# A change to a kernel

A Trainium2 kernel in raw Bass. Each change is traced through the code before it is run; then its result is given, and at the end why.

## The inputs

The reference program's inputs, by name, type and shape:

~~~text
x: float32 [4, 256, 256]
ctx_2048: float32 [4, 1601, 256]
mask_BxSx4224_bf0: bool [4, 256, 528]
L0_attn_w_qkv: float32 [768, 256]
L0_attn_w_out: float32 [256, 256]
L0_xattn_wq: float32 [256, 256]
L0_xattn_wk: float32 [256, 256]
L0_xattn_wv: float32 [256, 256]
L0_xattn_wo: float32 [256, 256]
L0_ffn_w_gate: float32 [1024, 256]
L0_ffn_w_up: float32 [1024, 256]
L0_ffn_w_down: float32 [256, 1024]
L1_attn_Wq: float32 [256, 2048]
L1_attn_Wkvc: float32 [256, 64]
L1_attn_Wkdec: float32 [64, 512]
L1_attn_Wvdec: float32 [64, 512]
L1_attn_Wqrope: float32 [256, 1024]
L1_attn_Wkrope: float32 [64, 256]
L1_attn_Wo: float32 [3072, 256]
L1_xattn_Wq: float32 [256, 256]
L1_xattn_Wg: float32 [256, 256]
L1_xattn_bg: float32 [256]
L1_xattn_Wkv: float32 [512, 256]
L1_xattn_Wo: float32 [256, 256]
L1_ffn_w_gate: float32 [256, 8]
L1_ffn_w1: float32 [8, 256, 512]
L1_ffn_w3: float32 [8, 256, 512]
L1_ffn_w2: float32 [8, 512, 256]
~~~

## The kernel

This version passes the check below. Parts that the changes do not touch are left out, as marked.

~~~python
import numpy as np
import concourse.bass as bass
from concourse import mybir
from contextlib import ExitStack
F32 = mybir.dt.float32
F32R = mybir.dt.float32r
BF16 = mybir.dt.bfloat16
U32 = mybir.dt.uint32
I32 = mybir.dt.int32
ACT = mybir.ActivationFunctionType
ALU = mybir.AluOpType
AX = mybir.AxisListType.X
P = 128
B, S, E = 4, 256, 256
KT = E // P
TPB = S // P
NT = B * TPB
# ... lines 18 to 36 left out
H1, KV1, HD, RD, LAT = 16, 4, 128, 64, 64
RH = RD // 2
SC1 = float(HD + RD) ** -0.5
PAIRS = H1 // 2
Z_EPS = 1e-6
DX = 16
HT = P // DX
NE, TOPK, FI = 8, 2, 512
CAP = 30.0
FM = FI // P
TOKENS = B * S
# ... lines 48 to 55 stand in the diff
def constants():
    c = np.zeros((P, C_N), np.float32)
    c[:, C_ID:C_ID + P] = np.eye(P)
    q, k = np.arange(P)[:, None], np.arange(P)[None, :]
    d0 = q - k
    d1 = (q % WIN) + WIN - k
    c[:, C_WMASK:C_WMASK + P] = np.where((d0 >= 0) & (d0 <= WIN), 0, NEG)
    c[:, C_WMASK + P:C_WMASK + 2 * P] = np.where((d1 >= 0) & (d1 <= WIN), 0, NEG)
    c[:, C_BLK:C_BLK + P] = (q // D0) == (k // D0)
    c[:, C_HM:C_HM + 8] = (np.arange(P)[:, None] // D0) == np.arange(8)[None, :]
    c[:, C_TRI:C_TRI + NE * NE] = (np.arange(NE)[None, :] < np.arange(NE)[:, None]).reshape(1, -1)
# ... lines 67 to 72 stand in the diff
    c[:, C_SIN:C_SIN + H1 * RH] = np.sin(ang).reshape(1, -1)
    return c
def causal_bias():
    d = np.where(np.arange(P)[:, None] >= np.arange(P)[None, :], 0, NEG)
    return np.concatenate([d, np.zeros((P, P)), d], 1).astype(np.float32)
def build(nc, d, xs, ys, out):
    with ExitStack() as ctx:
        def sb(name, shape, dt=F32):
            return ctx.enter_context(nc.sbuf_tensor(name, shape, dt))
# ... lines 82 to 92 left out
            def cut(self, *shape, dt=F32):
                n = int(np.prod(shape))
                words = -(-n // 2) if dt == BF16 else n
                assert self.at + words <= self.words, (self.at, words, self.words)
                v = arena[:, self.base + self.at:self.base + self.at + words]
                self.at += words
                if dt != F32:
                    v = v.bitcast(dt)
                names = " ".join("abcd"[:len(shape)])
                if len(shape) == 1:
                    return v
                return v.rearrange(f"p ({names}) -> p {names}", **dict(zip("abcd", shape)))
        PS = [ctx.enter_context(nc.psum_tensor(f"bank{i}", [P, 512], F32)) for i in range(8)]
        cst = sb("cst", [P, C_N])
        ident = cst[:, C_ID:C_ID + P]
        blk = cst[:, C_BLK:C_BLK + P]
        hmask = cst[:, C_HM:C_HM + 8]
        tri = cst[:, C_TRI:C_TRI + NE * NE].rearrange("p (a b) -> p a b", a=NE)
        ident16 = sb("ident16", [P, P], BF16)
        cbias = sb("cbias", [P, 3 * P], BF16)
# ... lines 113 to 119 stand in the diff
        mv = sb("mv", [P, 4, 2])
        rstd = sb("rstd", [P, 4])
        w_qkv = sb("w_qkv", [P, KT, 3 * E])
        w_x0 = sb("w_x0", [P, 4, KT, E])
        w_x1_split, = same_place(w_x1_split=5 * KT * E)
# ... lines 125 to 143 left out
        U2, U1, U3 = Region(0, N2), Region(N2, N1), Region(N2 + N1, N3)
        ctxT, ctxR = [None, None], [None, None]
        for n in (LO, HI):
            U1.start(n * SLOT)
            ctxT[n] = U1.cut(KT, CTX)
            ctxR[n] = U1.cut(CB, E + 2)
        U1.start(SLOT)
        vpad = U1.cut(2, 3, H0 * D0P)
# ... lines 152 to 158 stand in the diff
        w_qT = U1.cut(H1, E)
        w_qr_at = U1.at
        w_qr = U1.cut(KT, H1, RD)
        w_rot = U1.cut(H1, RH)
        U1.start(KT * H1 * P + PAIRS * E)
        w_qh = U1.cut(KT, H1, P)
        U1.start(w_qr_at)
        dx = [U1.cut(2, KT, S), U1.cut(2, KT, S)]
        w_f32 = U2.cut(3, 2 * FF)
        U2.start(0)
        w_oh = U2.cut(H1, E)
# ... lines 170 to 209 left out
        late = Region(NE * EXP_W, N2 + N1 + N3 - NE * EXP_W)
        eq = late.cut(2, 512)
        qf = late.cut(2, KT, S)
        eat = late.cut(2, KT, S)
        eav = late.cut(2, TPB, E)
        late.start(9984 - (NE * EXP_W - N2 - N1))
# ... lines 216 to 222 stand in the diff
        hT = late.cut(FM, P)
        yt = late.cut(2, E)
        late.start(router_at)
        rt = late.cut(NT, NE)
        rt2 = late.cut(NT, NE)
        wgt = late.cut(NT, NE)
        slots = late.cut(NT, NE)
        rtop = late.cut(NT)
        rsm = late.cut(NT)
        rsi = late.cut(NT)
        shi = late.cut(NT)
        ssm = late.cut(NT)
        w_lo, w_hi = late.cut(NT), late.cut(NT)
        rcmp = late.cut(TPB, NE, NE)
        rcm2 = late.cut(TPB, NE, NE)
        kept16 = late.cut(NT, NE, dt=BF16)
# ... lines 239 to 245 stand in the diff
        eskip = late.cut(NE)
        tcmp = late.cut(TILES, NE)
        tab = late.cut(2, TILES)
        table = late.cut(2, TILES, dt=I32)
        y_lo = arena[:, 0:NT * E].rearrange("p (t e) -> p t e", t=NT)
        y_hi = arena[:, NT * E:2 * NT * E].rearrange("p (t e) -> p t e", t=NT)
# ... lines 252 to 262 left out
        names = """ld_const ld_x ld_xrow ld_attn0 ld_x0 ld_x1 ld_ctxT ld_ctxR ld_ffn ld_lat ld_cbias ld_wq ld_wo ld_out
            const_set ln_var ln_rstd ln_done xT_raw xT_done
            a_q a_k0 a_k1v0 a_v12 a_q_sb a_k0_sb a_k1_sb a_v_sb a_s a_max a_exp a_rinv a_norm
            a_pt a_pt_even a_pt_odd a_o a_o_sb a_y ld_rest ld_wo0
            b_q b_k b_v hi_part lo_part c_Thi c_Tlo c_Rhi c_Rlo wk_split b_s b_max b_exp b_t b_pt_hi b_pt b_o b_o_sb b_ot b_ot_sb b_y
            x_k x_exp x_kf x_kf_hi x_kf_lo x_m1 x_m1_sb x_m1T x_m1T_sb x_kv x_kvbd
            w_abs w_sum w_scale w_round w_tern
            f_sc f_fac f_round f_q f_qT f_qT_sb f_gu f_sig f_h f_hsc f_hround f_hq f_hqT f_hqT_sb f_y
# ... lines 271 to 277 stand in the diff
        G = {n: sem(n) for n in names}
        y_got = ("y_got01", "y_got23", "y_got45", "y_got67")
        def r32(a):
            if a.dtype == F32R:
# ... lines 282 to 285 left out
            else:
                at -= N2
                t, rows = U1_split, N1
                if at % (N2 + N1 + N3) >= N1:
# ... lines 290 to 295 stand in the diff
        def _(sp):
            def load(dst, src, s):
                sp.dma_start(dst, src).then_inc(G[s], 16)
            load(xT[:, :, 0:S], d["xT"][:, :, 0:S], "ld_x")
            load(w_qkv[:, :, :], d["w_qkv"], "ld_attn0")
            load(cst[:, :], d["cst"], "ld_const")
            load(xT[:, :, S:B * S], d["xT"][:, :, S:B * S], "ld_rest")
            load(w_o0, d["w_o0"], "ld_wo0")
            load(x_row[:, :, :], d["x"].rearrange("(t p) e -> p t e", p=P), "ld_xrow")
            for n in range(4):
                load(w_x0[:, n, :, :], d[f"w_x0_{n}"], "ld_x0")
            def load_ctxT(b):
                load(ctxT[LO], d["ctxT"][b], "ld_ctxT")
            def load_ctxR(b):
                src = d["ctx"][b]
                load(ctxR[LO][:, 0:CB - 1, 0:E], src[0:(CB - 1) * P, :].rearrange("(t p) e -> p t e", p=P), "ld_ctxR")
                load(ctxR[LO][0:CLAST, CB - 1, 0:E], src[(CB - 1) * P:CTX, :], "ld_ctxR")
            load_ctxT(0)
            load_ctxR(0)
            for n in range(5):
                load(w_x1[:, n, :, :], d[f"w_x1_{n}"], "ld_x1")
            load(bg[:, :], d["bg"], "ld_x1")
            for n in range(3):
                load(w_f32[:, n, :], d[f"w_f{n}"], "ld_ffn")
            sp.wait_ge(G["const_set"], 6)
# ... lines 321 to 327 stand in the diff
            load(w_kd[:, :, :], d["w_kd"], "ld_lat")
            load(w_vd[:, :, :], d["w_vd"], "ld_lat")
            load(w_rt[:, :, :], d["w_rt"], "ld_lat")
            for b in range(1, B):
                sp.wait_ge(G["b_s"], 4 * TPB * b)
                sp.wait_ge(G["x_k"], CP * b)
                load_ctxT(b)
                sp.wait_ge(G["b_o"], TPB * b)
                sp.wait_ge(G["x_m1"], CP * b)
                load_ctxR(b)
            sp.wait_ge(G["w_tern"], 3)
            load(w_oh, d["w_oh"], "ld_wo")
            sp.wait_ge(G["b_o"], 2 * B)
            load(w_qT, d["w_qT"], "ld_wq")
            load(w_qr, d["w_qr"], "ld_wq")
            for n in range(NE):
                if n == 0:
                    sp.wait_ge(G["d_w"], NT)
                if (n + 1) * EXP_W > N2 >= n * EXP_W:
                    sp.wait_ge(G["d_y"], NT)
                    sp.wait_ge(G["d_o"], B * PAIRS)
                load(w_all[:, n, :], d["w_exp"][:, n, :], "ld_exp")
# ... lines 350 to 379 stand in the diff
            sp.wait_ge(G["ld_out"], 16 * NT)
        @block.gpsimd
        def _(pool):
            g = nc.gpsimd
            g.memset(vpad, 0.0).then_inc(G["const_set"], 1)
            g.memset(ones[:, :], 1.0).then_inc(G["const_set"], 1)
            g.memset(magic[:, :], MAGIC).then_inc(G["const_set"], 1)
            g.memset(mhalf[:, :], -0.5).then_inc(G["const_set"], 1)
            pool.wait_ge(G["const_set"], 2)
            g.tensor_scalar(r32(ctxR[LO][:, :, E:E + 2]), ones[:, 0:2 * CB].rearrange("p (t c) -> p t c", t=CB), 0.0, None, ALU.mult).then_inc(G["const_set"], 1)
            g.memset(zeros, 0.0).then_inc(G["const_set"], 1)
            pool.wait_ge(G["ld_const"], 16)
            g.tensor_copy(ident16[:, :], ident).then_inc(G["const_set"], 1)
            g.tensor_copy(wmask16, cst[:, C_WMASK:C_WMASK + 2 * P].rearrange("p (t k) -> p t k", t=2)).then_inc(G["const_set"], 1)
            pool.dma_start(cbias[:, :], d["cbias"]).then_inc(G["ld_cbias"], 16)
            steps = [0]
            def rstd_of(n):
                s = n % 4
                pool.wait_ge(G["ln_var"], n + 1)
                g.tensor_scalar(rstd[:, s:s + 1], mv[:, s, 1:2], LN_EPS, None, ALU.add).then_inc(G["pool_step"], 1)
# ... lines 400 to 402 left out
            for n in range(FILLS * B + 8):
                b, i = divmod(n, FILLS)
                if n < FILLS * B:
                    pool.wait_ge(G["a_rinv"], n + 1)
                    g.tensor_tensor(sm[:, n % 4, :, :], sm[:, n % 4, :, :],
                                    rinv[:, n % 8, :].unsqueeze(2).broadcast_to([P, 4, P]), ALU.mult).then_inc(G["a_norm"], 1)
                if i == 5 and b > 0:
                    for t in range(TPB):
                        rstd_of(2 * (b - 1) + t)
# ... lines 412 to 417 stand in the diff
                for n in range(CP * b, CP * (b + 1)):
                    words = 2 * E if n % CP < CP - 1 else E
                    pool.wait_ge(G["x_kf_hi"], n + 1)
                    low, high = r32(kf_lo[:, n % 3, 0:words]), r32(kf_hi[:, n % 2, 0:words])
                    g.tensor_tensor(low, kf_lo[:, n % 3, 0:words], high.bitcast(F32), ALU.subtract).then_inc(G["x_kf_lo"], 1)
                rstd_of(NT + 2 * b)
            rstd_of(2 * NT - 1)
            def rotate(dst, src, parts, heads, half):
                cos = cst[0:parts, C_COS:C_COS + heads * RH].rearrange("p (h r) -> p h r", h=heads)
                sin = cst[0:parts, C_SIN:C_SIN + heads * RH].rearrange("p (h r) -> p h r", h=heads)
                x1, x2 = src[:, :, 0:RH], src[:, :, RH:RD]
                o1, o2 = dst[:, :, 0:RH], dst[:, :, RH:RD]
                t = w_rot[0:parts, 0:heads, :]
                o, a1, b1, op = ((o1, x1, x2, ALU.subtract), (o2, x2, x1, ALU.add))[half]
# ... lines 432 to 445 left out
            def norm_p(p):
                for h in (2 * p, 2 * p + 1):
                    pool.wait_ge(G["d_rinv"], h + 1)
                    for j, (a, z) in enumerate(((0, 1), (1, 3))):
                        g.tensor_scalar(dp[:, h % 6, a:z, :], dp[:, h % 6, a:z, :], dri[:, h % 8, j:j + 1], 1.0,
                                        ALU.mult, ALU.mult).then_inc(G["d_norm"], 1)
# ... lines 452 to 459 left out
                rstd_of(3 * NT + 2 * (B - 1) + t)
            for b in range(B + 2):
                if b < B:
                    for t in range(TPB):
# ... lines 464 to 480 stand in the diff
        def _(act):
            a = nc.scalar
            act.wait_ge(G["const_set"], 8)
            def xT_copy(stage, b):
                n = stage * B + b
                act.wait_ge(G["xT_raw"], n + 1)
                a.activation(xT[:, :, b * S:(b + 1) * S], PS_xT[stage][:, :].rearrange("p (k t) -> p k t", k=KT),
                             ACT.Copy).then_inc(G["xT_done"], 1)
            def a_query(b):
                act.wait_ge(G["a_q"], b + 1)
                a.activation(qT[:, b % 2, :, :], PS[5][:, :].rearrange("p (k t) -> p k t", k=KT), ACT.Copy,
                             scale=float(D0) ** -0.5).then_inc(G["a_q_sb"], 1)
# ... lines 493 to 684 left out
            act.wait_ge(G["xT_done"], B + 1)
# ... lines 686 to 692 left out
            act.wait_ge(G["xT_done"], 2 * B)
            d_split_w(1)
            d_keys(0, 1)
            NP = B * PAIRS
            for p in range(NP + 4):
# ... lines 698 to 715 left out
                if 3 <= p < NP + 3:
                    act.wait_ge(G["d_o"], p - 2)
                    a.activation(doT[:, (p - 3) % DO_RING, :], PS[6][:, 0:S], ACT.Copy).then_inc(G["d_o_sb"], 1)
# ... lines 719 to 732 left out
            def r_tanh(b):
                act.wait_ge(G["r_log"], b + 1)
                a.activation(rt[:, 2 * b:2 * b + 2, :], PS[7][:, 0:TPB * NE].rearrange("p (t e) -> p t e", t=TPB), ACT.Tanh,
                             scale=1.0 / CAP).then_inc(G["r_act"], 1)
            def r_exp(b):
                act.wait_ge(G["r_v"], b + 1)
                a.activation(rt[:, 2 * b:2 * b + 2, :], rt2[:, 2 * b:2 * b + 2, :], ACT.Exp, scale=CAP).then_inc(G["r_exp"], 1)
            for b in range(B - 1):
                e_gate(b)
# ... lines 742 to 755 stand in the diff
                    act.wait_ge(G[f"m_st{slot}"], used)
                a.activation(yt[:, slot, :], PS[4][:, 0:E], ACT.Copy).then_inc(G["m_y_sb"], 1)
            def m_tokens(i, slot):
                act.wait_ge(G["m_xT"], i + 1)
                a.activation(xgT[:, slot, :, :], PS[5][:, 0:KT * P].rearrange("p (k t) -> p k t", k=KT),
                             ACT.Copy).then_inc(G["m_xT_sb"], 1)
            def m_step(i, h, slot, first=False, last=False, used=True):
                act.wait_ge(G["m_g"], i + 1)
                if not first:
                    act.wait_ge(G["m_h"], i)
                a.activation(sa, PS[0][:, :], ACT.Silu).then_inc(G["m_silu"], 1)
                if not last:
                    m_tokens(i + 1, 1 - slot)
                if not first:
                    m_rows(i - 1, 1 - slot, (h if slot else h - 1) * 16 if used else None)
# ... lines 771 to 781 left out
        def _(dve):
            v = nc.vector
            steps = [0]
            def link(ins):
                ins.then_inc(G["dve_step"], 1)
                steps[0] += 1
                dve.wait_ge(G["dve_step"], steps[0])
# ... lines 789 to 793 left out
            def ln_end(n):
                s, t = n % 4, n % NT
                dve.wait_ge(G["ln_rstd"], n + 1)
                v.tensor_scalar(x_row[:, t, :], res[:, s, :], mv[:, s, 0:1], rstd[:, s:s + 1], ALU.subtract,
                                ALU.mult).then_inc(G["ln_done"], 1)
            def add_rows(bank, at, t):
                return lambda o: v.tensor_tensor(o, PS[bank][:, at:at + E], x_row[:, t, :], ALU.add)
            dve.wait_ge(G["const_set"], 8)
            def a_keys0(b, g):
                dve.wait_ge(G["a_k0"], b + 1)
                v.tensor_tensor(kmask[:, b % 2, 0, 4 * g:4 * g + 4, :], PS[6][:, 0:S].unsqueeze(1).broadcast_to([P, 4, S]),
                                hmask[:, 4 * g:4 * g + 4].unsqueeze(2).broadcast_to([P, 4, S]), ALU.mult).then_inc(G["a_k0_sb"], 1)
# ... lines 806 to 830 left out
            def lo(out, src, high, s):
                v.tensor_tensor(r32(out), src, r32(high).bitcast(F32), ALU.subtract).then_inc(G[s], 1)
# ... lines 833 to 863 left out
            def b_out(u):
                dve.wait_ge(G["b_o"], u + 1)
                v.tensor_scalar(xo, PS[7][:, 0:E], bsum[:, 5:6], None, ALU.mult).then_inc(G["b_o_sb"], 1)
# ... lines 867 to 872 left out
            def f_quant(t):
                dve.wait_ge(G["f_round"], t + 1)
                v.tensor_scalar(fq[:, t, :], fr, MAGIC, QMAX, ALU.subtract, ALU.min).then_inc(G["f_q"], 1)
            def f_factors(a, z):
                dve.wait_ge(G["f_sc"], z)
                v.tensor_tensor(fs[:, a:z, 3:5], fs[:, a:z, 1:2].broadcast_to([P, z - a, 2]),
                                wsc[:, 0:2].unsqueeze(1).broadcast_to([P, z - a, 2]), ALU.mult).then_inc(G["f_fac"], 1)
# ... lines 880 to 886 left out
            def b_split_qk(b):
                dve.wait_ge(G["hi_part"], 3 * b + 1)
                v.scalar_tensor_tensor(out=r32(xq[LO]), in0=PS[0][:, :].rearrange("p (k t) -> p k t", k=KT), scalar=float(E) ** -0.5,
                                       in1=r32(xq[HI]).bitcast(F32), op0=ALU.mult, op1=ALU.subtract).then_inc(G["lo_part"], 1)
# ... lines 891 to 901 left out
            for b in range(B):
# ... lines 903 to 908 left out
                for c in range(CP):
# ... lines 910 to 914 left out
                    v.scalar_tensor_tensor(out=k1, in0=PS[KBANKS[c % 4]][:, 0:words], scalar=0.0,
                                           in1=k1, op0=ALU.max, op1=ALU.add).then_inc(G["x_kf"], 1)
# ... lines 917 to 934 left out
                for k in range(KT):
                    v.tensor_scalar(kvd[:, b, k, P:P + HT], hmask, m1[:, k, E:E + 1], None, ALU.mult).then_inc(G["dve_step"], 1)
                    steps[0] += 1
                v.tensor_tensor(kvd[:, b, :, 0:P], PS[6][:, 0:KT * P].rearrange("p (k e) -> p k e", k=KT),
                                blk.unsqueeze(1).broadcast_to([P, KT, P]), ALU.mult).then_inc(G["x_kvbd"], 1)
# ... lines 940 to 958 left out
            def f_hidden(t):
                j, i = t % 2, t
                for c in range(2):
                    dve.wait_ge(G["f_sig"], 2 * t + c + 1)
                    dve.wait_ge(G["f_gu"], 4 * t + 2 * c + 2)
                    v.tensor_tensor(hh[:, j, c * 512:(c + 1) * 512], sg[:, c, :], PS[2 + 2 * c][:, :], ALU.mult).then_inc(G["f_h"], 1)
# ... lines 965 to 969 left out
                v.tensor_tensor(fh[:, j, 3:4], fh[:, j, 2:3], fs[:, i, 4:5], ALU.mult).then_inc(G["f_hsc"], 1)
                v.tensor_tensor(fh[:, j, 4:5], fh[:, j, 1:2], wsc[:, 2:3], ALU.mult).then_inc(G["dve_step"], 1)
                steps[0] += 1
            def f_hidden_quant(t):
                j = t % 2
                dve.wait_ge(G["f_hround"], t + 1)
                v.tensor_scalar(hq[:, j, :], hr, MAGIC, QMAX, ALU.subtract, ALU.min).then_inc(G["f_hq"], 1)
# ... lines 977 to 1018 left out
            NP = B * PAIRS
# ... lines 1020 to 1044 left out
                        ln_end(3 * NT + 2 * (b - 1) + t)
            d_ln(NT - 2)
            d_ln(NT - 1)
            for t in range(TPB):
                ln_end(3 * NT + 2 * (B - 1) + t)
# ... lines 1050 to 1058 stand in the diff
                link(v.tensor_reduce(rtop[:, at], rt[:, at, :], AX, ALU.max))
                v.tensor_tensor(rt2[:, at, :], rt[:, at, :], each(rtop, at), ALU.subtract).then_inc(G["r_v"], 1)
            def each(x, at):
                return x[:, at].unsqueeze(2).broadcast_to([P, TPB, NE])
            def r_choose(b):
                at = slice(2 * b, 2 * b + 2)
                dve.wait_ge(G["r_exp"], b + 1)
                link(v.tensor_reduce(rsm[:, at], rt[:, at, :], AX, ALU.add))
                link(v.reciprocal(rsi[:, at], rsm[:, at]))
                link(v.tensor_tensor(wgt[:, at, :], rt[:, at, :], each(rsi, at), ALU.mult))
                other = wgt[:, at, :].unsqueeze(2).broadcast_to([P, TPB, NE, NE])
                own = wgt[:, at, :].unsqueeze(3).broadcast_to([P, TPB, NE, NE])
                link(v.tensor_tensor(rcm2, other, own, ALU.is_equal))
                link(v.tensor_tensor(rcm2, rcm2, tri.unsqueeze(1).broadcast_to([P, TPB, NE, NE]), ALU.mult))
                link(v.tensor_tensor(rcmp, other, own, ALU.is_gt))
                link(v.tensor_tensor(rcmp, rcmp, rcm2, ALU.add))
                link(v.tensor_reduce(rt2[:, at, :], rcmp, AX, ALU.add))
                link(v.tensor_scalar(rt2[:, at, :], rt2[:, at, :], float(TOPK), None, ALU.is_lt))
                v.tensor_copy(kept16[:, at, :], rt2[:, at, :]).then_inc(G["r_kept"], 1)
                link(v.tensor_tensor(wgt[:, at, :], wgt[:, at, :], rt2[:, at, :], ALU.mult))
            def r_place(b):
                at = slice(2 * b, 2 * b + 2)
                dve.wait_ge(G["r_count"], b + 1)
                first = cst[:, C_EROW:C_EROW + NE].unsqueeze(1).broadcast_to([P, TPB, NE])
                link(v.tensor_tensor(slots[:, at, :], PS[7][:, TPB * NE:2 * TPB * NE].rearrange("p (t e) -> p t e", t=TPB),
                                     first, ALU.add))
                link(v.tensor_tensor(slots[:, at, :], slots[:, at, :], rt2[:, at, :], ALU.mult))
                pair_rows(tok_rows, at, "r_rows")
# ... lines 1087 to 1094 left out
            v.tensor_scalar(before16, cbias[:, 0:P], 0.0, None, ALU.is_lt).then_inc(G["r_set"], 1)
            v.tensor_copy(ones16, ones[:, :]).then_inc(G["r_set"], 1)
            def e_ln(b):
                dve.wait_ge(G["e_y"], b + 1)
                for t in range(TPB):
                    ln_begin(4 * NT + 2 * b + t, add_rows(3, t * E, 2 * b + t))
            def e_features(b):
# ... lines 1102 to 1104 left out
                v.scalar_tensor_tensor(out=qf[:, s, :, :].rearrange("p k t -> p (k t)"), in0=PS[4 + s][:, :], scalar=0.0,
                                       in1=eq[:, s, :], op0=ALU.max, op1=ALU.add).then_inc(G["e_qf"], 1)
            def e_divide(b):
                dve.wait_ge(G["e_nd"], 2 * b + 2)
                parts = lambda t: PS[t][:, 0:KT * (P + HT)].rearrange("p (f c) -> p f c", f=KT)
                for t in range(TPB):
                    ins = v.tensor_scalar(eri[:, t, :].rearrange("p (f h) -> p f h", f=KT), parts(t)[:, :, P:P + HT],
                                          Z_EPS, None, ALU.add)
# ... lines 1113 to 1117 left out
                for t in range(TPB):
                    v.tensor_tensor(eav[:, b % 2, t, :].rearrange("p (f h d) -> p f h d", f=KT, h=HT),
                                    parts(t)[:, :, 0:P].rearrange("p f (h d) -> p f h d", h=HT),
                                    eri[:, t, :].rearrange("p (f h) -> p f h", f=KT).unsqueeze(3).broadcast_to([P, KT, HT, DX]),
                                    ALU.mult).then_inc(G["e_av"], 1)
            def e_gated(b):
                dve.wait_ge(G["e_avT"], b + 1)
# ... lines 1125 to 1135 stand in the diff
                    e_gated(b)
# ... lines 1137 to 1148 stand in the diff
            link(v.tensor_tensor(ecmp, count.unsqueeze(2).broadcast_to([P, NE, NE]),
                                 thr.unsqueeze(1).broadcast_to([P, NE, NE]), ALU.is_gt))
            link(v.tensor_reduce(etiles, ecmp, AX, ALU.add))
            link(v.tensor_tensor(ecm2, tri, etiles.unsqueeze(1).broadcast_to([P, NE, NE]), ALU.mult))
            link(v.tensor_reduce(eends, ecm2, AX, ALU.add))
            link(v.tensor_tensor(eends, eends, etiles, ALU.add))
            link(v.tensor_scalar(eskip, etiles, -float(P), float(TOKENS), ALU.mult, ALU.add))
            link(v.tensor_tensor(tcmp, tile_no.unsqueeze(2).broadcast_to([P, TILES, NE]),
                                 eends.unsqueeze(1).broadcast_to([P, TILES, NE]), ALU.is_ge))
            link(v.tensor_reduce(tab[:, 0, :], tcmp, AX, ALU.add))
            link(v.tensor_tensor(tcmp, tcmp, eskip.unsqueeze(1).broadcast_to([P, TILES, NE]), ALU.mult))
            link(v.tensor_reduce(tab[:, 1, :], tcmp, AX, ALU.add))
            link(v.scalar_tensor_tensor(out=tab[:, 1, :], in0=tile_no, scalar=float(P), in1=tab[:, 1, :], op0=ALU.mult, op1=ALU.add))
# ... lines 1162 to 1173 stand in the diff
                v.tensor_tensor(hs, sa, PS[1][:, :], ALU.mult).then_inc(G["m_h"], 1)
            def m_hiddenT(i):
                dve.wait_ge(G["m_hT"], i + 1)
                v.tensor_copy(hT, PS[2][:, :].rearrange("p (m t) -> p m t", m=FM)).then_inc(G["m_hT_sb"], 1)
            m_hidden(0)
            with dve.Fori(0, TILES - 1) as i:
                m_hiddenT(i)
                m_hidden(i + 1)
# ... lines 1182 to 1188 stand in the diff
                                                  op0=ALU.mult, op1=ALU.add)
                return add
            for t in range(NT + 1):
                if t < NT:
                    ln_begin(5 * NT + t, add_experts(t))
# ... lines 1194 to 1196 left out
        def _(pe):
# ... lines 1198 to 1203 left out
            def to_xT(stage, b):
                pe.wait_ge(G["ln_done"], (0, 2, 3, 4)[stage] * NT + 2 * b + 2)
                for k in range(KT):
                    for t in range(TPB):
                        ins = mm(PS_xT[stage][:, k * S + t * P:k * S + (t + 1) * P], x_row[:, 2 * b + t, k * P:(k + 1) * P],
                                 ident, is_transpose=True)
                ins.then_inc(G["xT_raw"], 1)
            pe.wait_ge(G["const_set"], 8)
# ... lines 1212 to 1274 left out
            def a_project_out(b):
# ... lines 1276 to 1279 left out
                else:
                    pe.wait_ge(G["xT_done"], b)
                last = H0 * D0P // P - 1
# ... lines 1283 to 1324 left out
            def b_project_qk(b):
                seq = lambda k: xT[:, k, b * S:(b + 1) * S]
                pe.wait_ge(G["xT_done"], b + 1)
# ... lines 1328 to 1403 left out
            def x_keys(b):
                wk = lambda k: [w_x1[:, 0, k, :], wk_hi[:, k, :]]
                def key_fill(c):
                    if c < 2:
                        if b > 0:
                            pe.wait_ge(G["b_pt"], 8 * b)
                        else:
                            pe.wait_ge(*((G["xT_done"], B) if c else (G["a_pt_odd"], FILLS * B // 2)))
# ... lines 1412 to 1457 left out
            def f_transpose(b):
# ... lines 1459 to 1461 left out
                else:
                    pe.wait_ge(*((G["f_qT_sb"], b) if b < 3 else (G["xT_done"], B + b - 2)))
# ... lines 1464 to 1482 left out
            pe.wait_ge(G["const_set"], 9)
# ... lines 1484 to 1547 left out
            def d_latent(b):
                seq = lambda k: xT[:, k, b * S:(b + 1) * S]
                pe.wait_ge(G["xT_done"], B + b + 1)
# ... lines 1551 to 1581 left out
            def d_query(p):
                b, q = divmod(p, PAIRS)
                pe.wait_ge(G["xT_done"], B + b + 1)
                if p == 0:
                    pe.wait_ge(G["f_sig"], 2 * NT)
                elif p == 1:
                    pe.wait_ge(G["xT_done"], 2 * B)
# ... lines 1589 to 1600 left out
            pe.wait_ge(G["xT_done"], 2 * B - 1)
# ... lines 1602 to 1627 left out
            def d_values(p):
# ... lines 1629 to 1632 left out
                else:
                    pe.wait_ge(G["d_o_sb"], p)
# ... lines 1635 to 1639 left out
            def d_out(t):
                b = t // TPB
                pe.wait_ge(G["d_o_sb"], PAIRS * (b + 1))
                if t % TPB == 0 and b > 0:
                    pe.wait_ge(G["xT_done"], 2 * B + b)
# ... lines 1645 to 1651 left out
            NP = B * PAIRS
# ... lines 1653 to 1676 left out
            def e_feature_rows(bank, b, n, s):
                pe.wait_ge(G["xT_done"], 2 * B + b + 1)
# ... lines 1679 to 1682 left out
            def e_gate(b):
                if b == 0:
                    pe.wait_ge(G["d_q_sb"], NP)
                elif b == 2:
                    pe.wait_ge(G["d_exp"], 4 * NP)
                e_feature_rows(b, b, 3, "e_g")
            def e_query(b):
                pe.wait_ge(*((G["e_qf"], b - 1) if b >= 2 else (G["d_t_sb"], 2 * NP)))
# ... lines 1691 to 1705 left out
            def e_out(b):
                pe.wait_ge(G["e_at"], b + 1)
                pe.wait_ge(*((G["ln_var"], 4 * NT + 2 * b) if b else (G["e_sig"], 8)))
                for t in range(TPB):
                    ins = project(PS[3][:, t * E:(t + 1) * E], lambda k: eat[:, b % 2, k, t * P:(t + 1) * P], lambda k: w_x1[:, 4, k, :])
                ins.then_inc(G["e_y"], 1)
            def r_logits(b):
                pe.wait_ge(G["xT_done"], 3 * B + b + 1)
                if b > 1:
                    pe.wait_ge(G["r_rows"], 2 * (b - 1))
                for t in range(TPB):
                    ins = project(PS[7][:, t * NE:(t + 1) * NE], lambda k: xT[:, k, b * S + t * P:b * S + (t + 1) * P],
                                  lambda k: w_rt[:, k, :])
                ins.then_inc(G["r_log"], 1)
            def r_count(b):
                pe.wait_ge(G["r_kept"], b + 1)
                if b + 1 < B:
                    pe.wait_ge(G["r_act"], b + 2)
                if b > 0:
                    pe.wait_ge(G["r_rows"], 2 * b)
                else:
                    pe.wait_ge(G["r_set"], 2)
                for t in range(2 * b, 2 * b + 2):
                    at = TPB * NE + t % 2 * NE
                    o = PS[7][:, at:at + NE]
                    for u in range(t):
                        mm(o, ones16, kept16[:, u, :], start=u == 0, stop=False)
                    ins = mm(o, before16, kept16[:, t, :], start=t == 0)
                if b == B - 1:
                    at = 2 * TPB * NE
                    for t in range(NT):
                        ins = mm(PS[7][:, at:at + NE], ones16, kept16[:, t, :], start=t == 0, stop=t == NT - 1)
                ins.then_inc(G["r_count"], 1)
            for b in range(B - 1):
                e_gate(b)
            pe.wait_ge(G["ln_var"], 4 * NT)
# ... lines 1742 to 1760 stand in the diff
                pe.wait_ge(G[f"m_x{slot}"], count)
                for k in range(KT):
                    ins = mm(PS[5][:, k * P:(k + 1) * P], xg[:, slot, k * P:(k + 1) * P], ident, is_transpose=True)
                ins.then_inc(G["m_xT"], 1)
            def m_half(n, e, slot, s):
                ins = project(PS[n][:, :], lambda k: xgT[:, slot, k, :],
                              lambda k: w_all[:, bass.ds(e, 1), (n * KT + k) * FI:(n * KT + k + 1) * FI])
# ... lines 1768 to 1773 left out
            def m_down(i, e, free=True):
                pe.wait_ge(G["m_hT_sb"], i + 1)
                if free:
                    pe.wait_ge(G["m_y_sb"], i)
# ... lines 1778 to 1781 left out
            def m_step(i, h, slot, first=False, last=False, free=True):
                e = expert(i)
                pe.wait_ge(G["m_xT_sb"], i + 1)
                m_half(0, e, slot, "m_g")
                if not first:
                    m_hiddenT(i - 1)
                if not last:
                    m_tokens(1 - slot, (h + (2 if slot else 1)) * 16)
                m_half(1, e, slot, "m_u")
                if not first:
                    m_down(i - 1, expert(i - 1), free)
            pe.wait_ge(G["ld_exp"], 16 * NE)
            pe.wait_ge(G["r_table"], 1)
# ... lines 1795 to 1807 left out
def kernel(**inputs):
# ... lines 1809 to 1828 left out
    a["eye4"] = np.ascontiguousarray(np.broadcast_to(np.eye(LAT, dtype=np.float32)[:, None], (LAT, KV1, LAT)))
    halves = lambda w, h: w.reshape(-1, h, RH, 2).transpose(0, 1, 3, 2).reshape(-1, h, RD)
    a["w_kr"] = np.ascontiguousarray(halves(i["L1_attn_Wkrope"], KV1))
    a["w_kd"] = np.ascontiguousarray(i["L1_attn_Wkdec"].reshape(LAT, KV1, HD).transpose(2, 1, 0))
    a["w_vd"] = np.ascontiguousarray(i["L1_attn_Wvdec"].reshape(LAT, KV1, HD).transpose(2, 1, 0))
    a["w_rt"] = pack(i["L1_ffn_w_gate"])
    a["w_qT"] = np.ascontiguousarray(i["L1_attn_Wq"].reshape(E, H1, HD).transpose(2, 1, 0))
    a["w_qr"] = np.ascontiguousarray(halves(i["L1_attn_Wqrope"], H1).reshape(KT, P, H1, RD).transpose(1, 0, 2, 3))
    a["w_oh"] = np.ascontiguousarray(i["L1_attn_Wo"].reshape(H1, HD + RD, E)[:, :HD].transpose(1, 0, 2))
    per = lambda w: w.reshape(NE, -1, P, w.shape[2]).transpose(2, 0, 1, 3).reshape(P, NE, -1)
    a["w_exp"] = np.concatenate([per(i[f"L1_ffn_w{n}"]) for n in (1, 3, 2)], axis=2)
# ... lines 1840 to 1847 stand in the diff
~~~

## The check

Each version is built for the chip and then run in the instruction-level simulator with its race detector on. The run must end, and the outputs must be finite and agree with the reference within bounds. A version can fail by a data race, a semaphore race, a deadlock, NaN or inf, wrong values, a read of memory that it has not written, or a refusal by the build. The simulator fills memory that was never written with NaN and refuses most reads of bytes that still belong to an earlier tile.

## Change 1, to the kernel above

~~~diff
--- before.py
+++ after.py
@@ -48,8 +48,8 @@
 TILES = TOKENS * TOPK // P + NE - 1
 ROWS = NE * TOKENS + (TILES - TOKENS * TOPK // P) * P
 EXP_W = 2 * KT * FI + FM * E
-C_ID, C_WMASK, C_BLK, C_HM, C_TRI, C_COS, C_SIN, C_THR, C_EROW, C_TILE, C_N = (
-    int(n) for n in np.cumsum([0, P, 2 * P, P, 8, NE * NE, H1 * RH, H1 * RH, NE, NE, TILES]))
+C_ID, C_WMASK, C_BLK, C_HM, C_TRI, C_COS, C_SIN, C_THR, C_EROW, C_TILE, C_TOK, C_N = (
+    int(n) for n in np.cumsum([0, P, 2 * P, P, 8, NE * NE, H1 * RH, H1 * RH, NE, NE, TILES, TOPK * NT]))
 NEG = -1e30
 LO, HI = 0, 1
 KBANKS = (4, 5, 0, 1)
@@ -67,6 +67,8 @@
     c[:, C_THR:C_THR + NE] = P * np.arange(NE)
     c[:, C_EROW:C_EROW + NE] = TOKENS * np.arange(NE) + 1
     c[:, C_TILE:C_TILE + TILES] = np.arange(TILES)
+    c[:, C_TOK:C_TOK + NT] = 1 + P * np.arange(NT)[None, :] + np.arange(P)[:, None]
+    c[:, C_TOK + NT:C_TOK + 2 * NT] = TOKENS
     freqs = (1.0 / np.float32(10000.0) ** (np.arange(0, RD, 2, dtype=np.float32) / np.float32(RD))).astype(np.float32)
     ang = np.outer(np.arange(H1, dtype=np.float32), freqs).astype(np.float32)
     c[:, C_COS:C_COS + H1 * RH] = np.cos(ang).reshape(1, -1)
@@ -113,7 +115,8 @@
         ones = sb("ones", [P, P])
         magic = sb("magic", [P, 1])
         mhalf = sb("mhalf", [P, 1])
-        x_row = sb("x_row", [P, NT, E])
+        x_ids = sb("x_ids", [P, NT, E + 2])
+        x_row = x_ids[:, :, 0:E]
         xT = sb("xT", [P, KT, B * S])
         res = sb("res", [P, 4, E])
         stats = sb("stats", [P, 4, 6])
@@ -152,7 +155,7 @@
         w_o0 = U1.cut(H0 * D0P // P, E)
         oT = U1.cut(H0 * D0P // P, S)
         wmask16 = U1.cut(2, P, dt=BF16)
-        zeros = U1.cut(E)
+        zeros = U1.cut(E + 2)
         U1.start(0)
         w_qe = U1.cut(KT, H1, P)
         w_vo = U1.cut(PAIRS, E)
@@ -216,7 +219,7 @@
         gate = late.cut(B, KT, S)
         router_at = late.at
         late.start(0)
-        xg = late.cut(2, E)
+        xg = late.cut(2, E + 2)
         xgT = late.cut(2, KT, P)
         sa = late.cut(FI)
         hs = late.cut(FI)
@@ -239,7 +242,7 @@
         before16 = late.cut(P, dt=BF16)
         ones16 = late.cut(P, dt=BF16)
         tok_rows = late.cut(2, NT, dt=U32)
-        out_rows = late.cut(2, NT, dt=U32)
+        y_ids = late.cut(2, dt=U32)
         chosen = late.cut(NT, NE)
         etiles = late.cut(NE)
         eends = late.cut(NE)
@@ -271,7 +274,7 @@
             d_w d_w_sb d_c d_c_sb d_k d_k_sb d_rot d_q d_q_sb d_s d_max d_exp d_rinv d_norm
             d_t d_t_sb d_o d_o_sb d_y
             e_g e_sig e_q e_exp e_qf e_nd e_av e_avT e_at e_y
-            ld_zero ld_exp r_set r_log r_act r_exp r_v r_kept r_count r_rows r_out_rows r_scat r_table
+            ld_zero ld_exp r_set r_log r_act r_exp r_v r_kept r_count r_rows m_ids r_scat r_table
             m_x0 m_x1 m_xT m_xT_sb m_g m_u m_silu m_h m_hT m_hT_sb m_y m_y_sb m_st0 m_st1
             y_got01 y_got23 y_got45 y_got67
             dve_step pool_step""".split()
@@ -290,6 +293,7 @@
                     t, rows, at = U3_split, N3, at - N1
             assert at < rows
             return bass.AP(t, at, [[rows, a.ap[0][1]]] + list(a.ap[1:]))
+        xs_words = xs.rearrange("r w -> (r w)").unsqueeze(1)
         block = ctx.enter_context(nc.Block())
         PS_xT = [PS[5], PS[0], PS[7], PS[6]]
         @block.sync
@@ -321,7 +325,7 @@
             xs_tiles = xs.rearrange("(t p) e -> p t e", p=P)
             for at in range(0, ROWS // P, NT):
                 n = min(NT, ROWS // P - at)
-                load(xs_tiles[:, at:at + n, :], zeros.unsqueeze(1).broadcast_to([P, n, E]), "ld_zero")
+                load(xs_tiles[:, at:at + n, :], zeros.unsqueeze(1).broadcast_to([P, n, E + 2]), "ld_zero")
             load(w_kvc[:, :, :], d["w_kvc"], "ld_lat")
             load(w_ki[:, :, 0:LAT], d["eye4"], "ld_lat")
             load(w_kr[:, :, :], d["w_kr"], "ld_lat")
@@ -350,30 +354,26 @@
             def load_rows(i, slot):
                 row = sp.value_load(table[0:1, 1, bass.ds(i, 1)], min_val=0, max_val=ROWS - P)
                 sp.dma_start(xg[:, slot, :], xs[bass.ds(row, P), :]).then_inc(G[f"m_x{slot}"], 16)
-            def store_rows(i, slot):
-                sp.wait_ge(G["m_y_sb"], i + 1)
-                sp.dma_start(ys[bass.ds(i * P, P), :], yt[:, slot, :]).then_inc(G[f"m_st{slot}"], 16)
-            def m_step(i, slot, first=False, last=False):
-                if not last:
-                    sp.wait_ge(G["m_xT"], i + 1)
-                    load_rows(i + 2, slot)
-                if not first:
-                    store_rows(i - 1, 1 - slot)
+            def m_step(i, slot):
+                sp.wait_ge(G["m_xT"], i + 1)
+                sp.wait_ge(G["m_ids"], i + 1)
+                load_rows(i + 2, slot)
             sp.wait_ge(G["r_table"], 2)
             sp.wait_ge(G["r_scat"], 16 * TOPK * NT)
             load_rows(0, 0)
             load_rows(1, 1)
-            m_step(0, 0, first=True)
+            m_step(0, 0)
             m_step(1, 1)
             m_step(2, 0)
             with sp.Fori(1, TILES // 2 - 1) as h:
                 m_step(h * 2 + 1, 1)
                 m_step(h * 2 + 2, 0)
-            m_step(TILES - 2, 1, last=True)
-            m_step(TILES - 1, 0, last=True)
-            store_rows(TILES - 1, 0)
             sp.wait_ge(G["m_st0"], 16 * (TILES // 2 + 1))
             sp.wait_ge(G["m_st1"], 16 * (TILES // 2))
+            for t in range(0, NT, 2):
+                for c, o in enumerate((y_lo, y_hi)):
+                    at = 1 + c * TOKENS + t * P
+                    load(o[:, t:t + 2, :], ys[at:at + 2 * P, :].rearrange("(t p) e -> p t e", p=P), y_got[t // 2])
             for t in range(NT):
                 sp.wait_ge(G["ln_done"], 5 * NT + t + 1)
                 sp.dma_start(out[t * P:(t + 1) * P, :], x_row[:, t, :]).then_inc(G["ld_out"], 16)
@@ -412,6 +412,8 @@
             pool.wait_ge(G["a_y"], B)
             pool.wait_ge(G["ld_zero"], 16 * (NE + 1))
             g.tensor_scalar(r32(ctxR[HI][:, :, E:E + 2]), ones[:, 0:2 * CB].rearrange("p (t c) -> p t c", t=CB), 1.0, None, ALU.mult).then_inc(G["const_set"], 1)
+            for c in range(TOPK):
+                g.tensor_copy(x_ids[:, :, E + c], cst[:, C_TOK + c * NT:C_TOK + (c + 1) * NT]).then_inc(G["const_set"], 1)
             for b in range(B):
                 if b > 0:
                     rstd_of(NT + 2 * b - 1)
@@ -464,17 +466,30 @@
                         rstd_of(4 * NT + 2 * b + t)
                 if b >= 2:
                     pool.wait_ge(G["r_rows"], 2 * b - 2)
+                if b == 2:
+                    pool.wait_ge(G["const_set"], 11)
                 for t in range(2 * b - 4, 2 * b - 2) if b >= 2 else ():
                     for c in range(TOPK):
-                        g.indirect_dma_start(xs, bass.IndirectOffsetOnAxis(ap=tok_rows[:, c, t:t + 1], axis=0),
-                                             x_row[:, t, :], None).then_inc(G["r_scat"], 16)
-            pool.wait_ge(G["r_out_rows"], 2)
-            pool.wait_ge(G["m_st0"], 16 * (TILES // 2 + 1))
-            pool.wait_ge(G["m_st1"], 16 * (TILES // 2))
-            for t in range(NT):
-                for c, o in enumerate((y_lo, y_hi)):
-                    g.indirect_dma_start(o[:, t, :], None, ys,
-                                         bass.IndirectOffsetOnAxis(ap=out_rows[:, c, t:t + 1], axis=0)).then_inc(G[y_got[t // 2]], 16)
+                        z = E + 1 + c
+                        g.indirect_dma_start(xs_words, bass.IndirectOffsetOnAxis(ap=tok_rows[:, c, t:t + 1], axis=0),
+                                             x_ids[:, t, 0:z], None).then_inc(G["r_scat"], 16)
+            def m_ids(i):
+                slot = i % 2
+                pool.wait_ge(G[f"m_x{slot}"], 16 * (i // 2 + 1))
+                if i >= 2:
+                    pool.wait_ge(G[f"m_st{slot}"], 16 * (i // 2))
+                g.tensor_scalar(y_ids[:, slot:slot + 1], xg[:, slot, E:E + 1], xg[:, slot, E + 1:E + 2], None, ALU.add).then_inc(G["m_ids"], 1)
+            m_ids(0)
+            for i in range(TILES):
+                slot = i % 2
+                if i + 1 < TILES:
+                    m_ids(i + 1)
+                else:
+                    pool.wait_ge(G[f"m_st{1 - slot}"], 16 * ((i + 1) // 2))
+                pool.wait_ge(G["m_ids"], i + 1)
+                pool.wait_ge(G["m_y_sb"], i + 1)
+                g.indirect_dma_start(ys, bass.IndirectOffsetOnAxis(ap=y_ids[:, slot:slot + 1], axis=0),
+                                     yt[:, slot, :], None).then_inc(G[f"m_st{slot}"], 16)
             for n in range(5 * NT, 6 * NT):
                 rstd_of(n)
         @block.scalar
@@ -742,14 +757,14 @@
             xT_copy(2, B - 1)
             e_gate(B - 1)
             e_exp(0)
-            for b in range(B + 2):
-                if b >= 2:
-                    r_exp(b - 2)
+            for b in range(B + 3):
                 if b + 1 < B:
                     e_exp(b + 1)
-                if 1 <= b <= B:
-                    xT_copy(3, b - 1)
-                    r_tanh(b - 1)
+                if b >= 3:
+                    r_exp(b - 3)
+                if 2 <= b <= B + 1:
+                    xT_copy(3, b - 2)
+                    r_tanh(b - 2)
             def m_rows(i, slot, used=None):
                 act.wait_ge(G["m_y"], i + 1)
                 if used is not None:
@@ -1050,9 +1065,10 @@
             def pair_rows(o, at, s):
                 link(v.tensor_reduce(shi[:, at], slots[:, at, :], AX, ALU.max))
                 link(v.tensor_reduce(ssm[:, at], slots[:, at, :], AX, ALU.add))
-                v.tensor_scalar(o[:, 1, at], shi[:, at], -1.0, None, ALU.add).then_inc(G[s], 1)
-                v.scalar_tensor_tensor(out=o[:, 0, at], in0=ssm[:, at], scalar=-1.0, in1=shi[:, at],
-                                       op0=ALU.add, op1=ALU.subtract).then_inc(G[s], 1)
+                link(v.scalar_tensor_tensor(out=ssm[:, at], in0=ssm[:, at], scalar=-1.0, in1=shi[:, at],
+                                            op0=ALU.add, op1=ALU.subtract))
+                v.tensor_scalar(o[:, 1, at], shi[:, at], -1.0, float(E + 2), ALU.add, ALU.mult).then_inc(G[s], 1)
+                v.tensor_scalar(o[:, 0, at], ssm[:, at], float(E + 2), None, ALU.mult).then_inc(G[s], 1)
             def r_top(b):
                 at = slice(2 * b, 2 * b + 2)
                 dve.wait_ge(G["r_act"], b + 1)
@@ -1125,11 +1141,13 @@
                 v.tensor_tensor(eat[:, b % 2, :, :], PS[2][:, :].rearrange("p (k t) -> p k t", k=KT), gate[:, b, :, :],
                                 ALU.mult).then_inc(G["e_at"], 1)
             e_features(0)
-            for b in range(B + 2):
+            for b in range(B + 3):
                 if b < B:
                     e_divide(b)
-                if b >= 2:
-                    r_top(b - 2)
+                if 1 <= b <= B:
+                    e_ln(b - 1)
+                if b >= 3:
+                    r_top(b - 3)
                 if b + 1 < B:
                     e_features(b + 1)
                 if b < B:
@@ -1137,12 +1155,9 @@
                 if 1 <= b <= B:
                     for t in range(TPB):
                         ln_end(4 * NT + 2 * (b - 1) + t)
-                if b >= 2:
-                    r_choose(b - 2)
-                if b < B:
-                    e_ln(b)
-                if b >= 2:
-                    r_place(b - 2)
+                if b >= 3:
+                    r_choose(b - 3)
+                    r_place(b - 3)
             count = PS[7][:, 2 * TPB * NE:(2 * TPB + 1) * NE]
             thr, tile_no = cst[:, C_THR:C_THR + NE], cst[:, C_TILE:C_TILE + TILES]
             ecmp, ecm2 = rcmp[:, 0, :, :], rcm2[:, 0, :, :]
@@ -1162,12 +1177,6 @@
             v.tensor_scalar(table[:, 0, :], tab[:, 0, :], float(NE - 1), None, ALU.min).then_inc(G["r_table"], 1)
             v.tensor_copy(table[:, 1, :], tab[:, 1, :]).then_inc(G["r_table"], 1)
             r_weights()
-            link(v.tensor_tensor(eends, eends, etiles, ALU.subtract))
-            link(v.tensor_scalar(eends, eends, float(P), 1.0, ALU.mult, ALU.add))
-            link(v.tensor_tensor(eends, eends, cst[:, C_EROW:C_EROW + NE], ALU.subtract))
-            link(v.tensor_tensor(slots, slots, eends.unsqueeze(1).broadcast_to([P, NT, NE]), ALU.add))
-            link(v.tensor_tensor(slots, slots, rt2, ALU.mult))
-            pair_rows(out_rows, slice(0, NT), "r_out_rows")
             def m_hidden(i):
                 dve.wait_ge(G["m_silu"], i + 1)
                 dve.wait_ge(G["m_u"], i + 1)
@@ -1182,7 +1191,7 @@
             m_hiddenT(TILES - 1)
             def add_experts(t):
                 def add(o):
-                    dve.wait_ge(G[y_got[t // 2]], 2 * 16 * TOPK)
+                    dve.wait_ge(G[y_got[t // 2]], 16 * TOPK)
                     link(v.scalar_tensor_tensor(out=o, in0=y_lo[:, t, :], scalar=w_lo[:, t:t + 1], in1=x_row[:, t, :],
                                                 op0=ALU.mult, op1=ALU.add))
                     return v.scalar_tensor_tensor(out=o, in0=y_hi[:, t, :], scalar=w_hi[:, t:t + 1], in1=o,
@@ -1742,19 +1751,21 @@
             to_xT(2, B - 1)
             e_query(0)
             e_gate(B - 1)
-            for b in range(B + 2):
+            for b in range(B + 3):
                 if b + 1 < B:
                     e_query(b + 1)
                 if b < B:
                     e_attend(b)
+                if 1 <= b <= B:
+                    e_out(b - 1)
+                if b < B:
                     e_transpose(b)
-                    e_out(b)
-                if 1 <= b <= B:
-                    pe.wait_ge(*((G["xT_done"], 3 * B + b - 1) if b > 1 else (G["d_o_sb"], NP)))
-                    to_xT(3, b - 1)
-                    r_logits(b - 1)
-                if b >= 2:
-                    r_count(b - 2)
+                if 2 <= b <= B + 1:
+                    pe.wait_ge(*((G["xT_done"], 3 * B + b - 2) if b > 2 else (G["d_o_sb"], NP)))
+                    to_xT(3, b - 2)
+                    r_logits(b - 2)
+                if b >= 3:
+                    r_count(b - 3)
             def expert(i):
                 return pe.value_load(table[0:1, 0, bass.ds(i, 1)], min_val=0, max_val=NE - 1)
             def m_tokens(slot, count):
@@ -1840,8 +1851,8 @@
     nc = bacc.Bacc("TRN2", target_bir_lowering=False, num_devices=1)
     dr = {k: nc.dram_tensor(f"in_{k}", v.shape, F32, kind="ExternalInput").ap() for k, v in a.items()}
     out = nc.dram_tensor("out", (B * S, E), F32, kind="ExternalOutput").ap()
-    xs = nc.dram_tensor("xs", (ROWS, E), F32, kind="Internal").ap()
-    ys = nc.dram_tensor("ys", (TILES * P, E), F32, kind="Internal").ap()
+    xs = nc.dram_tensor("xs", (ROWS, E + 2), F32, kind="Internal").ap()
+    ys = nc.dram_tensor("ys", (1 + TOPK * TOKENS, E), F32, kind="Internal").ap()
     build(nc, dr, xs, ys, out)
     r = run(nc, [{f"in_{k}": v for k, v in a.items()}], core_ids=[0])
     return r.results[0]["out"].reshape(B, S, E)
~~~

### Trace

**Step 1, inventory.**
- Constants: `C_TOK` adds 16 words to `cst`, holding token ids 1..1024, then `TOKENS`.
- `x_ids [P, NT, E+2]`, with `x_row` as a view of it. `zeros` and `xg` get 2 more words per row.
- `out_rows` is replaced by `y_ids` (2 words, U32), and semaphore `r_out_rows` by `m_ids`.
- `xs_words` is a one-word-per-row view of `xs`. The zero loads are 258 wide.
- SP: `store_rows` is gone, `m_step` waits on `m_ids`, and y rows are loaded directly.
- Pool: two copies into `x_ids` (`const_set` 10 and 11), scatters by word offset, `m_ids`, and scatters to `ys`.
- ACT, DVE and PE: the router trails one more batch, over `range(B + 3)`, and `e_ln`/`e_out` trail one batch.
- `pair_rows` multiplies by 258. The `out_rows` arithmetic is gone. The `y_got` wait is 32.
- DRAM: `xs (ROWS, 258)`, `ys (2049, E)`.

**Step 2, xs row contents.** Are all 258 words defined? ROWS//P = 64+7 = 71, so `range(0, 71, 8)` gives 9 loads. Pool waits `ld_zero` 16*(NE+1) = 144, long before the scatters. The zeros memset is the sixth `const_set` increment, and SP waits for 6. The c=0 scatter writes 257 words and leaves the last at 0; c=1 writes 258, the last being 1024. Ids are thus 1..1024, 1025..2048, and 0 for padding. The contents are defined.

**Step 3, offsets.** `slots` carries row+1. In-place `ssm = ssm - 1 - shi` gives the lower row, linked before use. `(shi - 1) * 258` peaks near 8191*258 = 2,113,278, below 2^24, so fp32 is exact. `xs_words` has an inner extent of 1, so an index on axis 0 counts words if the builder takes its multiplier from the view. The source is 257 or 258 wide against a one-wide destination view. Whether the builder accepts that is not printed, and the Trainium skill does not say. This stays as residual risk. `r_weights` is partly left out; whether it reads `ssm`, which now holds low row rather than sum, cannot be seen.

**Step 4, x_ids.** The pool copies write columns E and E+1 from `cst` after its `ld_const` wait. Other writers of `x_row` touch columns 0..255 only. The scatters read on pool's queue after `wait_ge(const_set, 11)`. The increments come from one engine in order, with `ctxR[HI]` ninth, so PE's wait for 9 still means that write. The row values come from `ln_end` on DVE, ahead of the `r_rows` increments.

**Step 5, DVE and PE by hand.**
- PE b=0: query1, attend0, transpose0. DVE b=0: divide0, features1, gated0.
- PE b=1: query2, attend1, out0 (`e_at` 1), transpose1. DVE b=1: divide1, ln0 (`e_y` 1), features2, gated1, end0. Each wait names something earlier on the other queue.
- PE b=2: query3, attend2, out1 (`ln_var` 4NT+2, from ln0), transpose2, xT(3,0), logits0. `ln_done` 4NT+2 comes from end0.
- PE b=3: attend3, out2, transpose3, xT(3,1), logits1, count0 (`r_kept` 1, `r_act` 2). DVE b=3: divide3, ln2, top0 (`r_act` 1), gated3, end2, choose0, place0.
- PE b=4: out3, xT(3,2), logits2 (`r_rows` 2), count1. DVE b=4: ln3, top1, end3, choose1, place1.
- b=5 gives logits3 and count2; b=6 gives count3. No cycle shows.

**Step 6, ACT and pool in those trips.** ACT b=2: exp3, xT copy 0, tanh0. At b=3: r_exp0 (`r_v` 1, from top0), copy 1, tanh1, so `r_act` 2 is reached before choose0 must finish. At b=5: copy 3, tanh3; at b=6: r_exp3. Pool b=2: rstd 4 and 5 (ln2), then `r_rows` 2 from DVE b=3, whose end2 needs only those rstds. Pool b=3 serves end3 after that. It proceeds.

**Step 7, was a lost wait protecting banks?** attend1 now precedes out0, and so precedes PE's wait on `e_at` 1. Could it overwrite PS[0]/PS[1] under divide0? transpose0 needs the `eav` rows, whose `e_av` increments follow divide0's PSUM reads. The wait itself is in left-out lines, but its operand requires it. PS[2]: transpose1 follows out0, which waits for gated0. PS[3]: out1 waits for ln0's `ln_var`. `eat` slot 0: gated2 follows ln0, which waited for out0. PS[7]: logits1 follows copy 1, which ACT runs after tanh0; logits2 waits for place0. All are ordered.

**Step 8, expert ids.** `m_ids(i)` waits `m_x{slot}` 16*(i//2+1), and for i>=2 `m_st{slot}` 16*(i//2), which is scatter i-2. Trip 0: ids 0 and 1, then scatter 0. Trip 10: m_ids(11) waits `m_st1` 80, scatter 9. Trip 22: waits `m_st1` 176, scatter 21. Every scatter therefore follows completion of the preceding one, so writes of junk row 0 from different DMAs are ordered. Inside one DMA row 0 may repeat, and the Trainium skill's DMA page says that indices must be unique within one DMA and that one duplicate lands; here the repeats come from zero padding rows, so they carry the same bytes, and row 0 is never read. `y_ids` crosses Q7 cores into descriptor generation, and `wait_ge(m_ids, i + 1)` covers that.

**Step 9, xg and yt reuse.** SP's step i waits `m_xT` and `m_ids` at i+1, covering both readers of the slot. Loads run 0, 1, then i+2 for i = 0..20 (Fori h = 1..9), ending at 22. ACT's `m_st` waits keep their counts, and the scatters on `m_st0` and `m_st1` stay 12 and 11 in total. Scatter j needs load j+1, which needs `m_xT` j and `m_ids` j; neither depends on scatter j.

**Step 10, the y loads.** SP waits 16*12 and 16*11, hence all scatters and, through `m_y_sb`, all PE reads of `w_all` beneath `y_lo`/`y_hi`. Rows `1 + c*1024 + t*128` match the ids. All 2048 rows are written, since each token has two experts. Each `y_got` gets 2*16 = 32, the new threshold.

**Step 11, space and operands.** The `xg` to `yt` block is 516+5*512 = 3076 words, 4 into `eav`, which is dead by then. `x_ids` and `cst` grow 64 bytes each; the SBUF total cannot be formed. The `y_ids` add is a pool `tensor_scalar` with SBUF operands only.

**Step 12, weighing.** No fault was followed to a failure. The riskiest new access is the indirect `ys` scatter with repeated row 0, closed across DMAs by `pool.wait_ge(G[f"m_st{slot}"], 16 * (i // 2))` and by reads starting at row 1. Residual doubts are the one-word scatter view and the left-out `r_weights`. The forecast is a pass.

Verdict before the run: it passes the check (chance of passing: 77 in 100).

### Result

The version passed the check.

## Why change 1 passed

A near version failed with a data race:

~~~text
RaceCondition: Single-core race (core 0)
WRITE(ys) without proper synchronization with prior op WRITE(ys) that updates m_st1 to 176, but this WRITE only waited on m_st1 >= 160. Both are SDMA packets (numbered per (queue, engine) ring, over the whole run, in the order their producers registered them): prior is packets on SWDGE queue 0 (qPoolDynamic) engines 0,1,2,3,4,5,6,7,8,9,10,11,12,13,14,15 (#38 on engine 0); current is packets on SWDGE queue 0 (qPoolDynamic) engines 0,1,2,3,4,5,6,7,8,9,10,11,12,13,14,15 (#39 on engine 0): the two DMAs spray these bytes over their engines differently (or the simulator does not know which engine mo [cut]
[cut]
~~~

From that version to this one:

~~~diff
--- before.py
+++ after.py
@@ -474,28 +474,21 @@
                         g.indirect_dma_start(xs_words, bass.IndirectOffsetOnAxis(ap=tok_rows[:, c, t:t + 1], axis=0),
                                              x_ids[:, t, 0:z], None).then_inc(G["r_scat"], 16)
-            def m_ids(slot, loaded, stored=None):
-                pool.wait_ge(G[f"m_x{slot}"], loaded)
-                if stored is not None:
-                    pool.wait_ge(G[f"m_st{slot}"], stored)
+            def m_ids(i):
+                slot = i % 2
+                pool.wait_ge(G[f"m_x{slot}"], 16 * (i // 2 + 1))
+                if i >= 2:
+                    pool.wait_ge(G[f"m_st{slot}"], 16 * (i // 2))
                 g.tensor_scalar(y_ids[:, slot:slot + 1], xg[:, slot, E:E + 1], xg[:, slot, E + 1:E + 2], None, ALU.add).then_inc(G["m_ids"], 1)
-            def m_store(i, slot):
+            m_ids(0)
+            for i in range(TILES):
+                slot = i % 2
+                if i + 1 < TILES:
+                    m_ids(i + 1)
+                else:
+                    pool.wait_ge(G[f"m_st{1 - slot}"], 16 * ((i + 1) // 2))
                 pool.wait_ge(G["m_ids"], i + 1)
                 pool.wait_ge(G["m_y_sb"], i + 1)
                 g.indirect_dma_start(ys, bass.IndirectOffsetOnAxis(ap=y_ids[:, slot:slot + 1], axis=0),
                                      yt[:, slot, :], None).then_inc(G[f"m_st{slot}"], 16)
-            def m_steps(h):
-                m_ids(0, (h + 2) * 16, (h + 1) * 16)
-                m_store(h * 2 + 1, 1)
-                m_ids(1, (h + 2) * 16, (h + 1) * 16)
-                m_store(h * 2 + 2, 0)
-            m_ids(0, 16)
-            m_ids(1, 16)
-            m_store(0, 0)
-            m_steps(0)
-            with pool.Fori(1, TILES // 2 - 1) as h:
-                m_steps(h)
-            m_ids(0, (TILES // 2 + 1) * 16, TILES // 2 * 16)
-            m_store(TILES - 2, 1)
-            m_store(TILES - 1, 0)
             for n in range(5 * NT, 6 * NT):
                 rstd_of(n)
~~~

The place most likely to break is the scatter to `ys`. Padding rows of an expert tile carry id 0, so DMAs of different tiles can name row 0 of `ys`, and issuing them on one queue does not order their writes. The Trainium skill's DMA page says that only the completion semaphore does.

In this version, trip i calls `m_ids(i + 1)`, whose `pool.wait_ge(G[f"m_st{slot}"], 16 * (i // 2))` waits for scatter i-1 before scatter i is issued. The last trip has no next tile, so the `else` branch does it: `pool.wait_ge(G[f"m_st{1 - slot}"], 16 * ((i + 1) // 2))` gives `m_st1` >= 176 at i = 22.

The near version lacked that last wait. Its last `m_steps`, h = 9, waited for `m_st1` >= 160. Then `m_store(TILES - 2, 1)`, the eleventh slot-1 store, raised `m_st1` to 176, and `m_store(TILES - 1, 0)` followed with no wait on it. The message names those same values, 176 and 160. Its earlier pairs were ordered by the `m_ids` waits.

The message does not name the bytes; likely they are row 0. The y loads start at `at = 1 + c * TOKENS + t * P`, so a lost write there would reach no output on a chip (not run).

The trace in hindsight. The forecast was right. Step 8 decided it: trip 22 waits for `m_st1` 176, scatter 21.

Step 12 is false where it says the repeated row 0 is "closed across DMAs by `pool.wait_ge(G[f"m_st{slot}"], 16 * (i // 2))`". That line orders pairs only up to 20 and 21. The pair 21 and 22 is closed by the `else` line, whose counterpart the near version lacked.

Step 3's one-word scatter view and `r_weights`, and step 7's `e_transpose` wait, rested on left-out lines or unprinted builder behaviour. The pass settles the view's acceptance and the values in the simulator. Step 11's space total was not formed, and the build accepted it.

To carry over. When successive indirect DMAs may write a shared junk row, check that each waits for its predecessor's full completion count, and count the last pair separately when the wait sits inside the preparation of a next tile.
